# A change to a kernel

A Trainium2 kernel in raw Bass. Each change is traced through the code before it is run; then its result is given, and at the end why.

## The inputs

The reference program's inputs, by name, type and shape:

~~~text
L0_attn_x: float32 [32, 256, 128]
L0_attn_Wq: float32 [512, 128]
L0_attn_Wk: float32 [512, 128]
L0_attn_Wv: float32 [1024, 128]
L0_ffn_w1_w: float32 [512, 128]
L0_ffn_w1_s: float32 [512]
L0_ffn_w2_w: float32 [512, 128]
L0_ffn_w2_s: float32 [512]
L0_ffn_h1_w: float32 [512, 512]
L0_ffn_h1_s: float32 [512]
L0_ffn_h2_w: float32 [512, 512]
L0_ffn_h2_s: float32 [512]
L0_ffn_w3_w: float32 [128, 512]
L0_ffn_w3_s: float32 [128]
~~~

## The kernel

This version passes the check below. Lines that stand in the diff are not repeated here, as marked.

~~~python
from contextlib import ExitStack
import concourse.bass as bass
from concourse import mybir
F32 = mybir.dt.float32
F32R = mybir.dt.float32r
I32 = mybir.dt.int32
ACT = mybir.ActivationFunctionType
ALU = mybir.AluOpType
AX = mybir.AxisListType
P = 128
D = 128
# ... lines 12 to 20 stand in the diff
    H = wv.shape[0] // D
    R = wq.shape[0] // H
    PAIRS = B // 2
    TOK = 2 * N
    TT = TOK // P
    NT = N // P
    J = 2 * H
    VT = TT * H * D // TOK
    x_rows = x.rearrange("(i b) (t p) d -> i p (b t) d", b=2, p=P)
    out_rows = out.rearrange("(i b) (t p) d -> i p (b t) d", b=2, p=P)
    with ExitStack() as ctx:
        def sb(name, shape, dt=F32, at=None):
            return (at or ctx).enter_context(nc.sbuf_tensor(name, shape, dt))
        def sem(name):
            return ctx.enter_context(nc.semaphore(name))
        ident = sb("ident", [P, P])
        minus_half = sb("minus_half", [P, TT])
        NSC = 4 * KC + 2
        scales = sb("scales", [P, NSC])
        lo_max = sb("lo_max", [P, 8])
        lo_flag = sb("lo_flag", [P, 4])
        a_hi, a_lo = (sb(f"a_{s}", [P, H, D], F32R) for s in ("hi", "lo"))
        wv_hi, wv_lo = (sb(f"wv_{s}", [P, H * D], F32R) for s in ("hi", "lo"))
        w1_hi, w1_lo = (sb(f"w1_{s}", [P, HID], F32R) for s in ("hi", "lo"))
        w2_hi, w2_lo = (sb(f"w2_{s}", [P, HID], F32R) for s in ("hi", "lo"))
        h1_hi, h1_lo = (sb(f"h1_{s}", [P, KC, HID], F32R) for s in ("hi", "lo"))
        h2_hi, h2_lo = (sb(f"h2_{s}", [P, KC, HID], F32R) for s in ("hi", "lo"))
        w3_hi, w3_lo = (sb(f"w3_{s}", [P, KC, D], F32R) for s in ("hi", "lo"))
        with ExitStack() as early:
            wq_in = sb("wq_in", [R, H, D], at=early)
            wk_in = sb("wk_in", [R, H, D], at=early)
            wv_in = sb("wv_in", [P, H, D], at=early)
            w1_in = sb("w1_in", [P, KC, D], at=early)
            w2_in = sb("w2_in", [P, KC, D], at=early)
            h1_in = sb("h1_in", [P, KC, HID], at=early)
            h2_in = sb("h2_in", [P, KC, HID], at=early)
            w3_in = sb("w3_in", [P, HID], at=early)
# ... lines 58 to 68 stand in the diff
        at = sb("at", [P, N])
        x1 = sb("x1", [P, TT, D])
        x1t_hi, x1t_lo = (sb(f"x1t_{s}", [P, TOK], F32R) for s in ("hi", "lo"))
        silu_out = sb("silu_out", [P, 2, TOK])
        act32 = sb("act32", [P, RING, TOK])
        odd_hi, odd_lo = (sb(f"odd_{s}", [P, KC, TOK], F32R) for s in ("hi", "lo"))
        even_hi, even_lo = (sb(f"even_{s}", [P, KC, TOK], F32R) for s in ("hi", "lo"))
        yt = sb("yt", [P, TOK])
        y = sb("y", [P, TT, D])
        stats1, stats2 = (sb(f"stats{n}", [P, TT, 6]) for n in (1, 2))
        mv1, mv2 = (sb(f"mv{n}", [P, TT, 2]) for n in (1, 2))
        var_eps1, var_eps2 = (sb(f"var_eps{n}", [P, TT]) for n in (1, 2))
        rstd1, rstd2 = (sb(f"rstd{n}", [P, TT]) for n in (1, 2))
        bank = [ctx.enter_context(nc.psum_tensor(f"bank{n}", [P, 512], F32)) for n in range(8)]
        gp = bank[0:3]
        sc = bank[3:5]
        pt = bank[5:7]
        acc = bank[7]
        T_BANK = [gp[0], gp[1], sc[0], sc[1], gp[2], pt[0], gp[0], gp[1]]
        V_BANK = [pt[1], pt[0], gp[0], gp[1]] * 2
        AT_BANK = [gp[2], gp[2]]
# ... lines 90 to 96 stand in the diff
            "flag_turned", "flag_made", "zeroed", "scales_mm", "scales_ready", "held"))
        s_xin, s_res, s_yfree = sem("x_in_landed"), sem("res_landed"), sem("y_free")
        s_xt_mm, s_xt_hi, s_xt_lo = sem("xt_mm"), sem("xt_hi"), sem("xt_lo")
        s_t_mm, s_t_hi, s_t_lo = sem("t_mm"), sem("t_hi"), sem("t_lo")
        s_v_mm, s_v_hi, s_v_lo = sem("v_mm"), sem("v_hi"), sem("v_lo")
        s_sc, s_max, s_exp, s_inv, s_norm = (sem(n) for n in ("scores", "max", "exp", "inv", "norm"))
        s_pt_mm, s_pt_hi, s_pt_lo, s_pv = (sem(n) for n in ("pt_mm", "pt_hi", "pt_lo", "pv"))
        s_acc, s_at, s_radd = sem("acc_copied"), sem("at_mm"), sem("res_added")
        s_ve1, s_rs1, s_x1 = sem("var_eps1"), sem("rstd1"), sem("x1_ready")
        s_st1, s_mv1, s_st2, s_mv2 = sem("stats1"), sem("mv1"), sem("stats2"), sem("mv2")
        s_x1t_mm, s_x1t_hi, s_x1t_lo = sem("x1t_mm"), sem("x1t_hi"), sem("x1t_lo")
        s_z1, s_z2, s_silu, s_gate = sem("z1"), sem("z2"), sem("silu"), sem("gate")
        s_l2, s_l3 = sem("l2_mm"), sem("l3_mm")
        s_1hi, s_1lo, s_2hi, s_2lo, s_3hi, s_3lo = (
            sem(f"l{n}_{s}") for n in (1, 2, 3) for s in ("hi", "lo"))
        s_l4, s_yt, s_yt_mm, s_yadd = sem("l4_mm"), sem("yt_ready"), sem("yt_mm"), sem("y_added")
        s_ve2, s_rs2, s_y = sem("var_eps2"), sem("rstd2"), sem("y_ready")
        block = ctx.enter_context(nc.Block())
        def steps(eng, step):
            step(0, None, False)
            with eng.Fori(1, PAIRS - 1) as i:
                step(i, i - 1, False)
            step(PAIRS - 1, PAIRS - 2, True)
            step(None, PAIRS - 1, True)
        G_FFN = 4
        PREP = [(a_hi[:, 0:4, :], a_lo[:, 0:4, :]), (a_hi[:, 4:8, :], a_lo[:, 4:8, :]),
                (wv_hi[:, 0:512], wv_lo[:, 0:512]), (wv_hi[:, 512:1024], wv_lo[:, 512:1024]),
                (w1_hi[:, :], w1_lo[:, :]), (w2_hi[:, :], w2_lo[:, :])]
        PREP += [(h1_hi[:, c, :], h1_lo[:, c, :]) for c in range(KC)]
        PREP += [(h2_hi[:, c, :], h2_lo[:, c, :]) for c in range(KC)]
        PREP += [(w3_hi[:, :, :], w3_lo[:, :, :])]
        NPREP = len(PREP)
        def hold(eng, s, value):
            eng.wait_ge(s, value)
            eng.sem_inc(s_held)
        def prep_bank(g, like):
            b = bank[g % 8][:, :]
            return b.rearrange("p (c n) -> p c n", n=D) if len(like.shape) == 3 else b
        @block.sync
        def _(sp):
            sp.dma_start(x_in[:, :, :], x_rows[0]).then_inc(s_xin, 16)
            sp.dma_start(wq_in[:, :, :], wq.rearrange("(h r) d -> r h d", h=H)).then_inc(s_wqk, 16)
            sp.dma_start(wk_in[:, :, :], wk.rearrange("(h r) d -> r h d", h=H)).then_inc(s_wqk, 16)
            sp.dma_start(wv_in[:, :, :], wv.rearrange("(h p) d -> p h d", h=H)).then_inc(s_wv, 16)
            sp.dma_start(w1_in[:, :, :], w1_w.rearrange("(c p) d -> p c d", p=P)).then_inc(s_wf, 16)
            sp.dma_start(w2_in[:, :, :], w2_w.rearrange("(c p) d -> p c d", p=P)).then_inc(s_wf, 16)
            sp.dma_start(h1_in[:, :, :], h1_w.rearrange("(c p) d -> p c d", p=P)).then_inc(s_wf, 16)
            sp.dma_start(h2_in[:, :, :], h2_w.rearrange("(c p) d -> p c d", p=P)).then_inc(s_wf, 16)
            sp.dma_start(w3_in[:, :], w3_w).then_inc(s_wf, 16)
            for n, s in enumerate((w1_s, w2_s, h1_s, h2_s)):
                sp.dma_start(scales_in[n * KC:(n + 1) * KC, :], s.rearrange("(c p) -> c p", p=P)).then_inc(s_wf, 16)
            for n in (4 * KC, 4 * KC + 1):
                sp.dma_start(scales_in[n:n + 1, :], w3_s.rearrange("(a p) -> a p", a=1)).then_inc(s_wf, 16)
            sp.dma_start(res[:, :, :], x_rows[0]).then_inc(s_res, 16)
            def step(i, f, last):
                if i is not None and not last:
                    sp.wait_ge(s_xt_mm, i + 1)
                    sp.dma_start(x_in[:, :, :], x_rows[i + 1]).then_inc(s_xin, 16)
                if f is not None:
                    if i is not None:
                        sp.wait_ge(s_x1, 2 * f + 2)
                        sp.dma_start(res[:, :, :], x_rows[i]).then_inc(s_res, 16)
                    sp.wait_ge(s_y, f + 1)
                    sp.dma_start(out_rows[f], y[:, :, :]).then_inc(s_yfree, 16)
            steps(sp, step)
            sp.wait_ge(s_yfree, 16 * (PAIRS + 1))
        @block.gpsimd
        def _(pool):
            nc.gpsimd.memset(ident[:, :], 0.0).then_inc(s_zero, 1)
            nc.gpsimd.memset(minus_half[:, :], -0.5).then_inc(s_zero, 1)
            nc.gpsimd.memset(y[:, :, :], 0.0).then_inc(s_yfree, 16)
# ... lines 168 to 173 stand in the diff
                                        ALU.subtract).then_inc(s_lo, 1)
            def layer_norm(count, first, n, src, dst, mv, var_eps, rstd, s_mv, s_ve, s_rs, s_out):
                tiles = slice(first, first + n)
                hold(pool, s_mv, (count + 1) * n)
                nc.gpsimd.tensor_scalar(var_eps[:, tiles], mv[:, tiles, 1], EPS, None,
                                        ALU.add).then_inc(s_ve, 1)
                pool.wait_ge(s_ve, count + 1)
                nc.gpsimd.tensor_tensor(rstd[:, tiles], var_eps[:, tiles], minus_half[:, tiles],
                                        ALU.pow).then_inc(s_rs, 1)
                hold(pool, s_rs, count + 1)
                for t in range(first, first + n):
                    last = nc.gpsimd.tensor_scalar(dst[:, t, :], src[:, t, :], mv[:, t, 0:1],
                                                   rstd[:, t:t + 1], ALU.subtract, ALU.mult)
                last.then_inc(s_out, 1)
            def norm1(f, b):
                layer_norm(2 * f + b, NT * b, NT, res, x1, mv1, var_eps1, rstd1, s_mv1, s_ve1, s_rs1, s_x1)
# ... lines 190 to 201 stand in the diff
                    layer_norm(f, 0, TT, x1, y, mv2, var_eps2, rstd2, s_mv2, s_ve2, s_rs2, s_y)
                if i is not None:
                    norm1(i, 0)
            steps(pool, step)
        @block.scalar
        def _(act):
            def copy(dst, src):
                return nc.scalar.activation(dst, src, ACT.Copy)
            for g, (hi, _lo) in enumerate(PREP):
                act.wait_ge(s_prep_mm, g + 1)
                copy(hi, prep_bank(g, hi)).then_inc(s_prep_hi, 1)
            act.wait_ge(s_scales_mm, 1)
            copy(scales[:, :], acc[:, 0:NSC]).then_inc(s_scales, 1)
            act.wait_ge(s_scales, 1)
            def xt_part(i):
                act.wait_ge(s_xt_mm, i + 1)
                copy(xt_hi[:, :], XT_BANK[:, :]).then_inc(s_xt_hi, 1)
            def acc_copy(i, b):
                act.wait_ge(s_pv, i * J + (b + 1) * H)
                if b == 1:
                    act.wait_ge(s_at, 2 * i + 1)
                elif not isinstance(i, int) or i > 0:
                    act.wait_ge(s_at, 2 * i)
# ... lines 225 to 236 stand in the diff
                if j >= RING:
                    act.wait_ge(s_pv, i * J + j - RING + 1)
                copy(pt_hi[:, j % RING, :, :], pt[j % 2].rearrange("p (t n) -> p t n", n=N)).then_inc(s_pt_hi, 1)
# ... lines 240 to 247 stand in the diff
                    for dst in (act32[:, c % RING, :], hi[:, c, :]):
# ... lines 249 to 254 stand in the diff
                    acc_copy(f, 1)
                if i is not None:
                    for h in range(H):
# ... lines 258 to 293 stand in the diff
        @block.vector
        def _(dve):
            def minus(dst, src, hi):
                return nc.vector.tensor_tensor(dst, src, hi.bitcast(F32), ALU.subtract)
            for g, (hi, lo) in enumerate(PREP):
                dve.wait_ge(s_prep_hi, g + 1)
                minus(lo, prep_bank(g, lo), hi).then_inc(s_prep_lo, 1)
            def xt_part(i):
                dve.wait_ge(s_xt_hi, i + 1)
                minus(xt_lo[:, :], XT_BANK[:, :], xt_hi[:, :]).then_inc(s_xt_lo, 1)
            def flag():
                dve.wait_ge(s_prep_lo, NPREP)
                for n, lo in enumerate((w1_lo[:, :], w2_lo[:, :], h1_lo[:, :, :], h2_lo[:, :, :], w3_lo[:, :, :])):
                    nc.vector.tensor_reduce(lo_max[:, n:n + 1], lo.bitcast(F32), AX.X if n < 2 else AX.XY,
                                            ALU.max, apply_absolute_value=True).then_inc(s_lomax, 1)
                dve.wait_ge(s_lomax, 5)
                nc.vector.tensor_reduce(lo_max[:, 5:6], lo_max[:, 0:5], AX.X, ALU.max).then_inc(s_lomax, 1)
                dve.wait_ge(s_flagt, 1)
                nc.vector.tensor_reduce(lo_flag[0:1, 0:1], acc[0:1, 0:P], AX.X, ALU.max).then_inc(s_flag, 1)
            def res_add(i, b):
                dve.wait_ge(s_at, 2 * i + b + 1)
                if b == 0:
                    dve.wait_ge(s_res, 16 * (i + 1))
                half = res[:, NT * b:NT * (b + 1), :]
                nc.vector.tensor_tensor(half, AT_BANK[b][:, 0:N].rearrange("p (t d) -> p t d", d=D), half,
                                        ALU.add).then_inc(s_radd, 1)
                dve.wait_ge(s_radd, 2 * i + b + 1)
                for t in range(NT * b, NT * (b + 1)):
                    nc.vector.bn_stats(stats1[:, t, :], res[:, t, :]).then_inc(s_st1, 1)
                for t in range(NT * b, NT * (b + 1)):
                    hold(dve, s_st1, i * TT + t + 1)
# ... lines 325 to 360 stand in the diff
                for j in range(J):
# ... lines 362 to 369 stand in the diff
                    if j == 0 and f is not None:
                        dve.wait_ge(s_x1t_hi, f + 1)
# ... lines 372 to 396 stand in the diff
                    for t in range(TT):
                        hold(dve, s_st2, f * TT + t + 1)
                        nc.vector.bn_aggr(mv2[:, t, :], stats2[:, t, :]).then_inc(s_mv2, 1)
            steps(dve, step)
        @block.tensor
        def _(pe):
            mm, turn = nc.tensor.matmul, nc.tensor.transpose
            def three(dst, w_hi, w_lo, m_hi, m_lo, start, stop):
                mm(dst, w_hi, m_hi, start=start, stop=False)
                mm(dst, w_hi, m_lo, start=False, stop=False)
                return mm(dst, w_lo, m_hi, start=False, stop=stop)
            def turns(dst, blocks, s_out):
                for n, b in enumerate(blocks):
                    last = turn(dst[:, n * P:(n + 1) * P], b, ident[:, :])
                last.then_inc(s_out, 1)
            def turn_x(i):
                pe.wait_ge(s_xin, 16 * (i + 1))
                turns(XT_BANK, [x_in[:, t, :] for t in range(TT)], s_xt_mm)
            pe.wait_ge(s_wqk, 32)
            for g in range(2):
                for h in range(4):
                    last = mm(bank[g][:, h * D:(h + 1) * D], wq_in[:, 4 * g + h, :], wk_in[:, 4 * g + h, :],
                              start=True, stop=True)
                last.then_inc(s_prep_mm, 1)
            pe.wait_ge(s_ident, 1)
            pe.wait_ge(s_wv, 16)
            for g in range(2):
                turns(bank[2 + g], [wv_in[:, 4 * g + h, :] for h in range(4)], s_prep_mm)
            pe.wait_ge(s_wf, 16 * 11)
            blocks = [[w1_in[:, c, :] for c in range(KC)], [w2_in[:, c, :] for c in range(KC)]]
            for w in (h1_in, h2_in):
                blocks += [[w[:, o, c * P:(c + 1) * P] for o in range(KC)] for c in range(KC)]
            blocks += [[w3_in[:, c * P:(c + 1) * P] for c in range(KC)]]
            for n, b in enumerate(blocks):
                g = G_FFN + n
                if g >= 8:
                    pe.wait_ge(s_prep_lo, g - 7)
                turns(bank[g % 8], b, s_prep_mm)
            pe.wait_ge(s_prep_lo, NPREP)
            turn_x(0)
            turn(acc[:, 0:NSC], scales_in[:, :], ident[0:NSC, 0:NSC]).then_inc(s_scales_mm, 1)
            pe.wait_ge(s_scales, 1)
            pe.wait_ge(s_lomax, 6)
            turn(acc[0:1, 0:P], lo_max[:, 5:6], ident[:, :]).then_inc(s_flagt, 1)
            pe.wait_ge(s_flag, 1)
            any_lo = pe.value_load(lo_flag[0:1, 0:1].bitcast(I32))
            def layer(o, dst, w_hi, w_lo, m_hi, m_lo, s_parts, f, with_lo):
                n = len(w_hi)
                for c in range(n):
                    if s_parts is not None and o == 0:
                        pe.wait_ge(s_parts, f * KC + c + 1)
                    mm(dst, w_hi[c], m_hi[c], start=(c == 0), stop=False)
                    last = mm(dst, w_hi[c], m_lo[c], start=False, stop=(c == n - 1 and not with_lo))
                    if with_lo:
                        last = mm(dst, w_lo[c], m_hi[c], start=False, stop=(c == n - 1))
                return last
            def either(emit):
                with pe.If(any_lo):
# ... lines 455 to 465 stand in the diff
                            pe.wait_ge(s_v_lo, i * VT + VT - 1 + n)
                        if n >= 3:
                            m = (n - 3) // 2
# ... lines 469 to 478 stand in the diff
                          [w_lo[:, c, cols] for c in range(KC)], [m_hi[:, c, :] for c in range(KC)],
                          [m_lo[:, c, :] for c in range(KC)], s_parts, f, with_lo).then_inc(s_out, 1)
            def layer4(f, with_lo):
                pe.wait_ge(s_3hi, f * KC + 2)
                layer(0, L4_BANK[:, :], [w3_hi[:, c, :] for c in range(KC)], [w3_lo[:, c, :] for c in range(KC)],
                      [odd_hi[:, c, :] for c in range(KC)], [odd_lo[:, c, :] for c in range(KC)],
                      s_3lo, f, with_lo).then_inc(s_l4, 1)
# ... lines 486 to 497 stand in the diff
                        pe.wait_ge(s_v_lo, i * VT + v - 3)
                    rows = slice((v // 2) * P, (v // 2 + 1) * P)
                    cols = slice((v % 2) * 512, (v % 2 + 1) * 512)
                    three(V_BANK[v][:, :], xt_hi[:, rows], xt_lo[:, rows], wv_hi[:, cols], wv_lo[:, cols],
                          True, True).then_inc(s_v_mm, 1)
            def scores(i, j):
                b, h = j // H, j % H
                if j < H:
                    pe.wait_ge(s_t_lo, i * H + max(h + 1, j + 3 if j < 2 else 0))
                if j >= 2:
                    pe.wait_ge(s_exp, i * J + j - 1)
                for nt in range(NT):
                    q = slice(b * N + nt * P, b * N + (nt + 1) * P)
                    m = slice(b * N, (b + 1) * N)
                    last = three(sc[j % 2][:, nt * N:(nt + 1) * N], t_hi[:, h, q], t_lo[:, h, q],
                                 xt_hi[:, m], xt_lo[:, m], True, True)
                last.then_inc(s_sc, 1)
            def turn_prob(i, j):
                pe.wait_ge(s_norm, i * J + j + 1)
                if j < 2:
# ... lines 518 to 524 stand in the diff
                pe.wait_ge(s_pt_lo, i * J + j + 1)
                if j == 0:
                    pe.wait_ge(s_v_lo, (i + 1) * VT)
                if j == H:
                    pe.wait_ge(s_acc, 2 * i + 1)
                for mt in range(NT):
                    v = slice(h * D, (h + 1) * D)
                    last = three(acc[:, b * N:(b + 1) * N], v_hi[:, b * NT + mt, v], v_lo[:, b * NT + mt, v],
                                 pt_hi[:, j % RING, mt, :], pt_lo[:, j % RING, mt, :],
                                 h == 0 and mt == 0, h == H - 1 and mt == NT - 1)
                last.then_inc(s_pv, 1)
# ... lines 536 to 541 stand in the diff
                if f is not None:
                    if i is not None:
# ... lines 544 to 583 stand in the diff
        "L0_ffn_w2_s", "L0_ffn_h1_w", "L0_ffn_h1_s", "L0_ffn_h2_w", "L0_ffn_h2_s", "L0_ffn_w3_w", "L0_ffn_w3_s"]
def kernel(**inputs):
    import numpy as np
    import concourse.bacc as bacc
    from concourse.bass_utils import run_bass_kernel_spmd
    nc = bacc.Bacc("TRN2", target_bir_lowering=False, num_devices=1)
    arrays, args = {}, []
    for name in _INS:
        a = np.ascontiguousarray(inputs[name])
        arrays[f"in_{name}"] = a
        args.append(nc.dram_tensor(f"in_{name}", a.shape, mybir.dt.from_np(a.dtype), kind="ExternalInput").ap())
    shape = arrays["in_L0_attn_x"].shape
    args.append(nc.dram_tensor("out_x", shape, F32, kind="ExternalOutput").ap())
    layer_kernel(nc, *args)
    r = run_bass_kernel_spmd(nc, [arrays], core_ids=[0])
    return r.results[0]["out_x"]
~~~

## The check

Each version is built for the chip and then run in the instruction-level simulator with its race detector on. The run must end, and the outputs must be finite and agree with the reference within bounds. A version can fail by a data race, a semaphore race, a deadlock, NaN or inf, wrong values, a read of memory that it has not written, or a refusal by the build. The simulator fills memory that was never written with NaN and refuses most reads of bytes that still belong to an earlier tile. The race detector takes semaphore waits and drains, with what follows from them, as order. Queue order serves between TensorE's matmuls and transposes, except in the row-tile case below; on another engine it does not order a compute instruction's write after an earlier compute instruction's read, whatever the distance. It also counts as data races, when nothing orders them, two engines on one PSUM bank and 32-partition quadrant, reads included; two matmuls from different row tiles of one tiling mode into one bank and quadrant; and two Pool instructions in which different Q7 cores both read or both write the same 16 partitions, the cores being counted from each operand's start partition. A wait on an engine's compute instruction covers its earlier compute instructions. Most reads of SBUF or PSUM bytes last written under another tensor's name are refused, padding included.

## Change 1, to the kernel above

~~~diff
--- before.py
+++ after.py
@@ -12,9 +12,10 @@
 HID = 512
 KC = HID // P
 EPS = 1e-5
-LEAD = 2
+LEAD = 3
+PRING = 4
 RING = 3
-L1_SLOT, L2_SLOT, L3_SLOT, L4_SLOT = 2, 6, 10, 13
+L1_SLOT, L2_SLOT, L3_SLOT, L4_SLOT = 2, 6, 10, 14
 AT0_SLOT = 12
 def layer_kernel(nc, x, wq, wk, wv, w1_w, w1_s, w2_w, w2_s, h1_w, h1_s, h2_w, h2_s, w3_w, w3_s, out):
     B, N, _ = x.shape
@@ -58,11 +59,11 @@
             scales_in = sb("scales_in", [NSC, P], at=early)
         t_hi, t_lo = (sb(f"t_{s}", [P, H, TOK], F32R) for s in ("hi", "lo"))
         v_hi, v_lo = (sb(f"v_{s}", [P, TT, H * D], F32R) for s in ("hi", "lo"))
-        prob = sb("prob", [P, RING, NT, N])
+        prob = sb("prob", [P, PRING, NT, N])
         pt_hi, pt_lo = (sb(f"pt_{s}", [P, RING, NT, N], F32R) for s in ("hi", "lo"))
-        neg_max = sb("neg_max", [P, RING, NT])
-        total = sb("total", [P, RING, NT])
-        inv_total = sb("inv_total", [P, RING, NT])
+        neg_max = sb("neg_max", [P, PRING, NT])
+        total = sb("total", [P, PRING, NT])
+        inv_total = sb("inv_total", [P, PRING, NT])
         x_in = sb("x_in", [P, TT, D])
         res = sb("res", [P, TT, D])
         xt_hi, xt_lo = (sb(f"xt_{s}", [P, TOK], F32R) for s in ("hi", "lo"))
@@ -90,7 +91,7 @@
         L1_BANK = [gp[n % 3] for n in range(2 * KC)]
         L2_BANK = [gp[2], gp[0], gp[1], gp[2]]
         L3_BANK = [gp[0], gp[1], gp[2], gp[0]]
-        L4_BANK, YT_BANK, XT_BANK, X1T_BANK = gp[1], gp[0], gp[1], gp[2]
+        L4_BANK, YT_BANK, XT_BANK, X1T_BANK = gp[1], gp[2], gp[1], gp[2]
         (s_wqk, s_wv, s_wf, s_ident, s_prep_mm, s_prep_hi, s_prep_lo, s_lomax, s_flagt, s_flag,
          s_zero, s_scales_mm, s_scales, s_held) = (sem(n) for n in (
             "wqk_in", "wv_in", "wf_in", "ident_made", "prep_mm", "prep_hi", "prep_lo", "lomax_made",
@@ -168,6 +169,11 @@
             pool.wait_ge(s_zero, 1)
             nc.gpsimd.affine_select(out=ident[:, :], in_=ident[:, :], compare_op=ALU.not_equal, fill=1.0,
                                     base=0, pattern=[[-1, P]], channel_multiplier=1).then_inc(s_ident, 1)
+            def norm(i, j):
+                pool.wait_ge(s_inv, i * J + j + 1)
+                nc.gpsimd.tensor_tensor(prob[:, j % PRING, :, :], prob[:, j % PRING, :, :],
+                                        inv_total[:, j % PRING, :].unsqueeze(2).to_broadcast([P, NT, N]),
+                                        ALU.mult).then_inc(s_norm, 1)
             def lo_part(f, c, hi, lo, s_in, s_lo):
                 pool.wait_ge(s_in, f * KC + c + 1)
                 nc.gpsimd.tensor_tensor(lo[:, c, :], act32[:, c % RING, :], hi[:, c, :].bitcast(F32),
@@ -190,12 +196,19 @@
             def step(i, f, last):
                 if f is not None:
                     norm1(f, 1)
-                if f is not None:
-                    for c in range(KC):
+                if i is not None:
+                    for j in range(LEAD - 1):
+                        norm(i, j)
+                for j in range(J):
+                    if i is not None and j + LEAD - 1 < J:
+                        norm(i, j + LEAD - 1)
+                    if f is None:
+                        continue
+                    for c in {L1_SLOT + 1: (0, 1), L1_SLOT + 2: (2, 3)}.get(j, ()):
                         lo_part(f, c, odd_hi, odd_lo, s_1hi, s_1lo)
-                    for c in range(KC):
+                    for c in {L2_SLOT: (0,), L2_SLOT + 1: (1, 2), L2_SLOT + 2: (3,)}.get(j, ()):
                         lo_part(f, c, even_hi, even_lo, s_2hi, s_2lo)
-                    for c in range(KC):
+                    for c in {L3_SLOT: (0,), L3_SLOT + 1: (1, 2), L3_SLOT + 2: (3,)}.get(j, ()):
                         lo_part(f, c, odd_hi, odd_lo, s_3hi, s_3lo)
                 if f is not None:
                     pool.wait_ge(s_yfree, 16 * (f + 1))
@@ -225,12 +238,12 @@
                 copy(at[:, :], acc[:, b * N:(b + 1) * N]).then_inc(s_acc, 1)
             def exp(i, j):
                 act.wait_ge(s_max, i * J + j + 1)
-                if j >= RING:
-                    act.wait_ge(s_pt_mm, i * J + j - RING + 1)
+                if j >= PRING:
+                    act.wait_ge(s_pt_mm, i * J + j - PRING + 1)
                 for nt in range(NT):
-                    last = nc.scalar.activation(prob[:, j % RING, nt, :], sc[j % 2][:, nt * N:(nt + 1) * N],
-                                                ACT.Exp, bias=neg_max[:, j % RING, nt:nt + 1],
-                                                accum_out=total[:, j % RING, nt:nt + 1])
+                    last = nc.scalar.activation(prob[:, j % PRING, nt, :], sc[j % 2][:, nt * N:(nt + 1) * N],
+                                                ACT.Exp, bias=neg_max[:, j % PRING, nt:nt + 1],
+                                                accum_out=total[:, j % PRING, nt:nt + 1])
                 last.then_inc(s_exp, 1)
             def pt_part(i, j):
                 act.wait_ge(s_pt_mm, i * J + j + 1)
@@ -240,8 +253,8 @@
             def v_part(i, v):
                 act.wait_ge(s_v_mm, i * VT + v + 1)
                 copy(v_hi[:, v // 2, (v % 2) * 512:(v % 2 + 1) * 512], V_BANK[v][:, :]).then_inc(s_v_hi, 1)
-            def gelus(f, banks, n_scale, hi, s_mm, s_out, s_lo):
-                for c in range(KC):
+            def gelus(f, chunks, banks, n_scale, hi, s_mm, s_out, s_lo):
+                for c in chunks:
                     act.wait_ge(s_mm, f * KC + c + 1)
                     if c >= RING:
                         act.wait_ge(s_lo, f * KC + c - RING + 1)
@@ -249,6 +262,13 @@
                         last = nc.scalar.activation(dst, banks[c][:, :], ACT.Gelu,
                                                     scale=scales[:, n_scale * KC + c:n_scale * KC + c + 1])
                     last.then_inc(s_out, 1)
+            def silus(f, chunks):
+                for c in chunks:
+                    act.wait_ge(s_z1, f * KC + c + 1)
+                    if c >= 2:
+                        act.wait_ge(s_gate, f * KC + c - 1)
+                    nc.scalar.activation(silu_out[:, c % 2, :], L1_BANK[2 * c][:, :], ACT.Silu,
+                                         scale=scales[:, c:c + 1]).then_inc(s_silu, 1)
             xt_part(0)
             def step(i, f, last):
                 if f is not None:
@@ -258,36 +278,33 @@
                         act.wait_ge(s_t_mm, i * H + h + 1)
                         copy(t_hi[:, h, :], T_BANK[h][:, :]).then_inc(s_t_hi, 1)
                     for v in range(VT):
-                        if v < LEAD:
-                            exp(i, v)
+                        if v % 2 == 0 and v < 2 * LEAD:
+                            exp(i, v // 2)
                         v_part(i, v)
                 for j in range(J):
+                    second = j in (L1_SLOT + 1, L2_SLOT + 1, L3_SLOT + 1) and f is not None
                     if i is not None:
-                        if j + LEAD < J:
+                        pt_part(i, j)
+                        if j + LEAD < J and not second:
                             exp(i, j + LEAD)
-                        pt_part(i, j)
                     if j == 0 and f is not None:
                         act.wait_ge(s_x1t_mm, f + 1)
                         copy(x1t_hi[:, :], X1T_BANK[:, :]).then_inc(s_x1t_hi, 1)
                     if i is not None and j == H + 1:
                         acc_copy(i, 0)
-                    if f is None:
-                        continue
-                    if j == L1_SLOT:
-                        for c in range(KC):
-                            act.wait_ge(s_z1, f * KC + c + 1)
-                            if c >= 2:
-                                act.wait_ge(s_gate, f * KC + c - 1)
-                            nc.scalar.activation(silu_out[:, c % 2, :], L1_BANK[2 * c][:, :], ACT.Silu,
-                                                 scale=scales[:, c:c + 1]).then_inc(s_silu, 1)
-                    if j == L2_SLOT:
-                        gelus(f, L2_BANK, 2, even_hi, s_l2, s_2hi, s_2lo)
-                    if j == L3_SLOT:
-                        gelus(f, L3_BANK, 3, odd_hi, s_l3, s_3hi, s_3lo)
-                    if j == L4_SLOT:
-                        act.wait_ge(s_l4, f + 1)
-                        nc.scalar.activation(yt[:, :], L4_BANK[:, :], ACT.Copy,
-                                             scale=scales[:, 4 * KC:4 * KC + 1]).then_inc(s_yt, 1)
+                    if f is not None:
+                        if j in (L1_SLOT, L1_SLOT + 1):
+                            silus(f, (0, 1) if j == L1_SLOT else (2, 3))
+                        if j in (L2_SLOT, L2_SLOT + 1):
+                            gelus(f, (0, 1) if j == L2_SLOT else (2, 3), L2_BANK, 2, even_hi, s_l2, s_2hi, s_2lo)
+                        if j in (L3_SLOT, L3_SLOT + 1):
+                            gelus(f, (0, 1) if j == L3_SLOT else (2, 3), L3_BANK, 3, odd_hi, s_l3, s_3hi, s_3lo)
+                        if j == L4_SLOT:
+                            act.wait_ge(s_l4, f + 1)
+                            nc.scalar.activation(yt[:, :], L4_BANK[:, :], ACT.Copy,
+                                                 scale=scales[:, 4 * KC:4 * KC + 1]).then_inc(s_yt, 1)
+                    if i is not None and j + LEAD < J and second:
+                        exp(i, j + LEAD)
                 if i is not None and not last:
                     xt_part(i + 1)
             steps(act, step)
@@ -325,36 +342,44 @@
                     nc.vector.bn_aggr(mv1[:, t, :], stats1[:, t, :]).then_inc(s_mv1, 1)
             def row_max(i, j):
                 dve.wait_ge(s_sc, i * J + j + 1)
-                nc.vector.tensor_reduce(neg_max[:, j % RING, :], sc[j % 2].rearrange("p (t m) -> p t m", m=N),
+                nc.vector.tensor_reduce(neg_max[:, j % PRING, :], sc[j % 2].rearrange("p (t m) -> p t m", m=N),
                                         AX.X, ALU.max, negate=True).then_inc(s_max, 1)
             def inverse(i, j):
                 dve.wait_ge(s_exp, i * J + j + 1)
-                nc.vector.reciprocal(inv_total[:, j % RING, :], total[:, j % RING, :]).then_inc(s_inv, 1)
-            def norm(i, j):
-                dve.wait_ge(s_inv, i * J + j + 1)
-                for nt in range(NT):
-                    last = nc.vector.tensor_scalar(prob[:, j % RING, nt, :], prob[:, j % RING, nt, :],
-                                                   inv_total[:, j % RING, nt:nt + 1], None, ALU.mult)
-                last.then_inc(s_norm, 1)
+                nc.vector.reciprocal(inv_total[:, j % PRING, :], total[:, j % PRING, :]).then_inc(s_inv, 1)
             def l1_hi(f, c):
                 dve.wait_ge(s_gate, f * KC + c + 1)
                 nc.vector.tensor_copy(odd_hi[:, c, :], act32[:, c % RING, :]).then_inc(s_1hi, 1)
             xt_part(0)
             flag()
+            def gates(f, chunks):
+                for c in chunks:
+                    dve.wait_ge(s_silu, f * KC + c + 1)
+                    dve.wait_ge(s_z2, f * KC + c + 1)
+                    if c >= RING:
+                        dve.wait_ge(s_1lo, f * KC + c - RING + 1)
+                    nc.vector.scalar_tensor_tensor(
+                        out=act32[:, c % RING, :], in0=L1_BANK[2 * c + 1][:, :], scalar=scales[:, KC + c:KC + c + 1],
+                        in1=silu_out[:, c % 2, :], op0=ALU.mult, op1=ALU.mult).then_inc(s_gate, 1)
+                    if c >= 1:
+                        l1_hi(f, c - 1)
+                if KC - 1 in chunks:
+                    l1_hi(f, KC - 1)
             def step(i, f, last):
                 if i is not None:
                     for h in range(H):
                         dve.wait_ge(s_t_hi, i * H + h + 1)
                         minus(t_lo[:, h, :], T_BANK[h][:, :], t_hi[:, h, :]).then_inc(s_t_lo, 1)
-                    for j in range(LEAD):
-                        row_max(i, j)
+                    row_max(i, 0)
+                    row_max(i, 1)
                 if f is not None:
                     res_add(f, 1)
                 if i is not None:
                     for v in range(VT):
-                        if v < LEAD:
-                            inverse(i, v)
-                            norm(i, v)
+                        if v == 3:
+                            row_max(i, 2)
+                        if v in (2, 4):
+                            inverse(i, v // 2 - 1)
                         dve.wait_ge(s_v_hi, i * VT + v + 1)
                         cols = slice((v % 2) * 512, (v % 2 + 1) * 512)
                         minus(v_lo[:, v // 2, cols], V_BANK[v][:, :], v_hi[:, v // 2, cols]).then_inc(s_v_lo, 1)
@@ -362,8 +387,8 @@
                     if i is not None:
                         if j + LEAD < J:
                             row_max(i, j + LEAD)
-                            inverse(i, j + LEAD)
-                            norm(i, j + LEAD)
+                        if j + LEAD - 1 < J:
+                            inverse(i, j + LEAD - 1)
                         dve.wait_ge(s_pt_hi, i * J + j + 1)
                         minus(pt_lo[:, j % RING, :, :], pt[j % 2].rearrange("p (t n) -> p t n", n=N),
                               pt_hi[:, j % RING, :, :]).then_inc(s_pt_lo, 1)
@@ -372,25 +397,14 @@
                         minus(x1t_lo[:, :], X1T_BANK[:, :], x1t_hi[:, :]).then_inc(s_x1t_lo, 1)
                     if j == AT0_SLOT and i is not None:
                         res_add(i, 0)
-                    if j == L1_SLOT and f is not None:
-                        for c in range(KC):
-                            dve.wait_ge(s_silu, f * KC + c + 1)
-                            dve.wait_ge(s_z2, f * KC + c + 1)
-                            if c >= RING:
-                                dve.wait_ge(s_1lo, f * KC + c - RING + 1)
-                            nc.vector.scalar_tensor_tensor(
-                                out=act32[:, c % RING, :], in0=L1_BANK[2 * c + 1][:, :], scalar=scales[:, KC + c:KC + c + 1],
-                                in1=silu_out[:, c % 2, :], op0=ALU.mult, op1=ALU.mult).then_inc(s_gate, 1)
-                            if c >= 1:
-                                l1_hi(f, c - 1)
-                        l1_hi(f, KC - 1)
+                    if j in (L1_SLOT, L1_SLOT + 1) and f is not None:
+                        gates(f, (0,) if j == L1_SLOT else (1, 2, 3))
+                if i is not None and not last:
+                    xt_part(i + 1)
                 if f is not None:
                     dve.wait_ge(s_yt_mm, f + 1)
                     nc.vector.tensor_tensor(x1[:, :, :], YT_BANK.rearrange("p (t d) -> p t d", d=D), x1[:, :, :],
                                             ALU.add).then_inc(s_yadd, 1)
-                if i is not None and not last:
-                    xt_part(i + 1)
-                if f is not None:
                     dve.wait_ge(s_yadd, f + 1)
                     for t in range(TT):
                         nc.vector.bn_stats(stats2[:, t, :], x1[:, t, :]).then_inc(s_st2, 1)
@@ -455,11 +469,11 @@
                     emit(True)
                 with pe.Else():
                     emit(False)
-            def layer1(i, f, with_lo):
-                for o in range(KC):
-                    cols = slice(o * P, (o + 1) * P)
-                    for which, (hi, lo, s_out) in enumerate(((w1_hi, w1_lo, s_z1), (w2_hi, w2_lo, s_z2))):
-                        n = 2 * o + which
+            def layer1(i, f, products, with_lo):
+                for n in products:
+                        o = n // 2
+                        cols = slice(o * P, (o + 1) * P)
+                        hi, lo, s_out = (w2_hi, w2_lo, s_z2) if n % 2 else (w1_hi, w1_lo, s_z1)
                         if n == 0:
                             pe.wait_ge(s_x1t_lo, f + 1)
                         if n in (0, 1) and i is not None:
@@ -469,10 +483,11 @@
                             pe.wait_ge(s_gate if (n - 3) % 2 else s_silu, f * KC + m + 1)
                         layer(o, L1_BANK[n][:, :], [hi[:, cols]], [lo[:, cols]], [x1t_hi[:, :]],
                               [x1t_lo[:, :]], None, f, with_lo).then_inc(s_out, 1)
-            def layer23(f, banks, w_hi, w_lo, m_hi, m_lo, s_prior, n_prior, s_parts, s_free, s_out, with_lo):
-                pe.wait_ge(s_prior, f * KC + n_prior)
-                for o in range(KC):
+            def layer23(f, chunks, banks, w_hi, w_lo, m_hi, m_lo, s_prior, n_prior, s_parts, s_free, s_out, with_lo):
+                for o in chunks:
                     cols = slice(o * P, (o + 1) * P)
+                    if o == 0:
+                        pe.wait_ge(s_prior, f * KC + n_prior)
                     if o == KC - 1:
                         pe.wait_ge(s_free, f * KC + 1)
                     layer(o, banks[o][:, :], [w_hi[:, c, cols] for c in range(KC)],
@@ -486,12 +501,14 @@
             def project_t(i):
                 pe.wait_ge(s_xt_lo, i + 1)
                 for h in range(H):
+                    if h == 4:
+                        pe.wait_ge(s_t_lo, i * H + 1)
                     if h >= 6:
                         pe.wait_ge(s_t_lo, i * H + h - 5)
                     three(T_BANK[h][:, :], a_hi[:, h, :], a_lo[:, h, :], xt_hi[:, :], xt_lo[:, :],
                           True, True).then_inc(s_t_mm, 1)
-            def project_v(i):
-                for v in range(VT):
+            def project_v(i, tiles):
+                for v in tiles:
                     if 1 <= v < 4:
                         pe.wait_ge(s_t_lo, i * H + 5 + v)
                     if v >= 4:
@@ -518,7 +535,7 @@
                     pe.wait_ge(s_v_lo, i * VT + 6 - j)
                 else:
                     pe.wait_ge(s_pt_lo, i * J + j - 1)
-                turns(pt[j % 2], [prob[:, j % RING, nt, mt * P:(mt + 1) * P]
+                turns(pt[j % 2], [prob[:, j % PRING, nt, mt * P:(mt + 1) * P]
                                   for mt in range(NT) for nt in range(NT)], s_pt_mm)
             def times_v(i, j):
                 b, h = j // H, j % H
@@ -536,6 +553,18 @@
             def turn_attention(i, b):
                 pe.wait_ge(s_acc, 2 * i + b + 1)
                 turns(AT_BANK[b], [at[:, t * P:(t + 1) * P] for t in range(NT)], s_at)
+            def ffn_part(i, f, j):
+                if j in (L1_SLOT, L1_SLOT + 1):
+                    n = range(0, 3) if j == L1_SLOT else range(3, 2 * KC)
+                    either(lambda w: layer1(i, f, n, w))
+                if j in (L2_SLOT, L2_SLOT + 1):
+                    o = (0, 1) if j == L2_SLOT else (2, 3)
+                    either(lambda w: layer23(f, o, L2_BANK, h1_hi, h1_lo, odd_hi, odd_lo, s_gate, 3, s_1lo, s_2hi, s_l2, w))
+                if j in (L3_SLOT, L3_SLOT + 1):
+                    o = (0, 1) if j == L3_SLOT else (2, 3)
+                    either(lambda w: layer23(f, o, L3_BANK, h2_hi, h2_lo, even_hi, even_lo, s_2hi, 2, s_2lo, s_3hi, s_l3, w))
+                if j == L4_SLOT:
+                    either(lambda w: layer4(f, w))
             def step(i, f, last):
                 if i is not None:
                     project_t(i)
@@ -544,40 +573,38 @@
                         pe.wait_ge(s_t_lo, i * H + 5)
                     turn_attention(f, 1)
                 if i is not None:
-                    for j in range(LEAD):
-                        scores(i, j)
-                    project_v(i)
+                    scores(i, 0)
+                    scores(i, 1)
+                    project_v(i, range(0, 4))
+                    scores(i, 2)
+                    project_v(i, range(4, VT))
                 for j in range(J):
                     if i is not None:
                         if j + LEAD < J:
                             scores(i, j + LEAD)
                         turn_prob(i, j)
+                        if j == J - 1 and not last:
+                            if f is not None:
+                                pe.wait_ge(s_yt, f + 1)
+                            turn_x(i + 1)
                         if j >= 2:
                             times_v(i, j - 2)
                     if f is not None:
                         if j == 0:
                             pe.wait_ge(s_x1, 2 * f + 2)
                             turns(X1T_BANK, [x1[:, t, :] for t in range(TT)], s_x1t_mm)
-                        if j == L1_SLOT:
-                            either(lambda w: layer1(i, f, w))
-                        if j == L2_SLOT:
-                            either(lambda w: layer23(f, L2_BANK, h1_hi, h1_lo, odd_hi, odd_lo, s_gate, 3, s_1lo, s_2hi, s_l2, w))
-                        if j == L3_SLOT:
-                            either(lambda w: layer23(f, L3_BANK, h2_hi, h2_lo, even_hi, even_lo, s_2hi, 2, s_2lo, s_3hi, s_l3, w))
-                        if j == L4_SLOT:
-                            either(lambda w: layer4(f, w))
+                        ffn_part(i, f, j)
                     if j == AT0_SLOT and i is not None:
                         if f is not None:
                             pe.wait_ge(s_3hi, f * KC + 3)
                         turn_attention(i, 0)
-                if i is not None:
-                    times_v(i, J - 2)
-                if f is not None:
+                if f is not None:
+                    if i is not None:
+                        pe.wait_ge(s_radd, 2 * i + 1)
                     pe.wait_ge(s_yt, f + 1)
                     turns(YT_BANK, [yt[:, t * P:(t + 1) * P] for t in range(TT)], s_yt_mm)
                 if i is not None:
-                    if not last:
-                        turn_x(i + 1)
+                    times_v(i, J - 2)
                     times_v(i, J - 1)
             steps(pe, step)
 _INS = ["L0_attn_x", "L0_attn_Wq", "L0_attn_Wk", "L0_attn_Wv", "L0_ffn_w1_w", "L0_ffn_w1_s", "L0_ffn_w2_w",
~~~

### Trace

1. Hunks in order.
- Constants: LEAD 3, PRING 4, L4_SLOT 14.
- Buffers: `prob`, `neg_max`, `total`, `inv_total` get PRING slots; `pt_hi/pt_lo` stay at RING.
- Banks: YT_BANK moves from gp[0] to gp[2].
- Pool: `norm(i, j)` is added and `lo_part` calls are spread over the j loop.
- ACT: `exp` uses PRING; `gelus`/`silus` take chunks; `pt_part` goes first; `exp` is late in "second" slots.
- DVE: `norm` is removed; `inverse` lags; `gates` is split; `xt_part(i+1)` moves ahead of the YT add.
- PE: `layer1`/`layer23` are split; `project_t` waits at h=4; `project_v` takes tiles; `turn_x` moves to j=15; YT turns gain an `s_radd` wait and precede `times_v(J-2)`.

2. Prob ring. Is slot j%4 free when `exp(i,j)` writes it? It waits `s_pt_mm` for i*J+j-3, so `turn_prob(j-4)` is done. That turn waited `s_norm`, and norm waited `s_inv`, so the readers of `total` and `inv_total` are also done. At i's first four slots, ACT has already passed `pt_part(i-1,15)`, which waited on `s_pt_mm` 16*i. `neg_max`: `row_max(j)` waits `s_sc`, and for j>=2 `scores(j)` waited for `exp(j-2)`; slot reuse is four back. For j<2, DVE has passed `inverse(i-1,15)`, which waited for exp 15. Closed.

3. Pool norm operands. `prob` and the broadcast `inv_total` are in SBUF, as are all of them; Pool touches no PSUM. All start at partition 0, so each core keeps its own partitions. Writers come first: exp writes `prob`, `inverse` writes `inv_total`, and `s_inv` covers both. Legal.

4. Lead-in, i given. PE: scores 0, 1, V tiles 0..3, scores 2, V tiles 4..7. `scores(2)` needs `s_exp` +1, which ACT gives at v=0 from `row_max(0)`. DVE at v=2 needs exp 0; at v=3 `row_max(2)` needs scores 2; at v=4 `inverse(1)` needs exp 1, which ACT did at v=2. ACT at v=4 does `exp(2)` after DVE v=3. No cycle.

5. Slot 3, could it deadlock? PE products 3..7 need silu 1, gate 1, silu 2, gate 2, silu 3. ACT does chunks 2, 3 before `exp(6)`. DVE at j=3 does `row_max(6)`, `inverse(5)` (exp 5 came at ACT j=2), then gates 1, 2, 3. Gate 3 waits `s_1lo` +1: Pool at j=3 does `norm(5)`, then `lo_part(0)` after `l1_hi(0)`, emitted with gate 1. `exp(6)` is wanted only by `inverse(6)` at DVE j=4 and `scores(8)` at PE j=5. Closes.

6. Slots 7 and 11. ACT's gelu c=3 waits for lo 0, which Pool does at j=6 or j=10 after `norm(8)` or `norm(12)`. Those need exp 8 and exp 12, done at ACT j=5 and j=9. PE's o=3 waits `s_free` +1, chunk 0 of the same layer, done one slot earlier. `act32` slot 0 between layers is guarded by PE's waits for all four lo parts at o=0. Closes.

7. `turn_x(i+1)` at j=15 writes gp[1]. Last user is L4, read by ACT's `yt` copy; `pe.wait_ge(s_yt, f + 1)` covers it. With f None the last user is V_BANK[7], covered by `times_v(i,0)` waiting `s_v_lo` for (i+1)*8. The `xt_hi` overwrite follows `s_xt_mm`, after `scores(15)` in TensorE order. ACT reaches the `yt` copy at j=14 after layer4 at PE j=14, so no cycle.

8. YT_BANK on gp[2], writes before. Earlier users are L3_BANK[2], read by ACT before `s_yt`, and AT_BANK[0], read by `res_add(i,0)`. The new `pe.wait_ge(s_radd, 2 * i + 1)` covers the latter. Closed on that side.

9. YT_BANK on gp[2], writes after. The reader is DVE's `tensor_tensor(x1, YT_BANK..., x1)` with `s_yadd`. The next writer in steps with i is `project_t` h=4, T_BANK[4]=gp[2]. It waits `s_t_lo` i*H+1, an instruction later than the add on DVE, so it is ordered. `turn_attention(f,1)` then waits `s_t_lo` i*H+5.

10. The final `step(None, PAIRS - 1, True)` has no `project_t`, and `if i is not None` skips the `s_t_lo` wait. PE goes straight to `turn_attention(PAIRS-1, 1)`, whose bank is AT_BANK[1] = gp[2]. Is DVE's add of f=PAIRS-2 ordered before it? The only wait is `pe.wait_ge(s_acc, 2 * i + b + 1)` with i=PAIRS-1, b=1, giving 2*PAIRS.

11. Following that wait: ACT's `acc_copy(PAIRS-1,1)` waits `s_pv` PAIRS*J and `s_at` 2*PAIRS-1. `s_pv` comes from `times_v(15)`, whose DVE wait is `s_pt_lo` PAIRS*J, from the subtraction at DVE j=15. In DVE's queue that stands before `dve.wait_ge(s_yt_mm, f + 1)` and the add. `s_at` is PE's own slot 12. PE's tail waits, `s_radd` 2i+1 and `s_yt`, are also earlier than the add. No PE wait on `s_yadd` or on anything after the add appears on this path.

12. So in the last step TensorE writes columns 0..255 of gp[2] while DVE's read of columns 0..511 of the same bank is unordered with it. With YT on gp[0] the next writer in that step was layer1 n=0, behind `s_x1t_lo`, which DVE issues after the add; the move lost that. The Trainium skill's PSUM page says a TensorE write and a VectorE read on one bank and quadrant must be kept apart by a semaphore. Two `times_v` calls and a copy stand between them in time, so values may well come out right, yet that is duration, not order.

13. Other tail accesses: `pt_hi` reuse is covered by `acc_copy(f,1)` waiting for all `s_pv`; `acc` by `s_v_lo`, whose v parts follow `acc_copy` on ACT. `res` is reloaded after `s_x1` 2f+2. These close.

14. Weighing: rings, slots and semaphore cycles close; no operand is illegal. The one fault is the gp[2] conflict between the YT add and the last attention turn, present on every schedule as missing order. The forecast is a data race report.

Verdict before the run: it fails with a data race (chance of passing: 5 in 100).

### Result

The version failed with a data race.

~~~text
PsumBankConflict: PSUM bank conflict (core 0): PE WRITE(bank2) and the earlier DVE READ(bank2) both use PSUM bank 2, partitions 0-31, and nothing orders them: the earlier instruction is DVE instruction #1479 and engine PE is only synchronized with DVE instructions through #1478.
Prior Instruction I-1763 : DVE TensorTensor wait:S[yt_mm]>=15 out=[dt.float32@x1_set:[[512, 128], [1, 512]]] in=[dt.float32@bank2_set:[[512, 128], [1, 512]], dt.float32@x1_set:[[512, 128], [1, 512]]] op=AluOpType.add  update:S[y_added]++1
Current Instruction I-3895 :  PE Matmult wait:S[acc_copied]>=32 out=[dt.float32@bank2_set:[[512, 128], [1, 128]]] in=[dt.float32@ident_set:[[128, 128], [1, 128]], dt.float32@at_set:[[256, 128], [1, 128]]] start_tensor_calc=True stop_tensor_calc=True is_transpose=True tile_size=(128, 128) tile_position=(0, 0) 
~~~

## Trying a fix

Steps 10 to 12 found this fault: bank2 is gp[2], DVE #1479 is the add behind yt_mm 15, and the PE Matmult behind acc_copied 32 is the last attention turn. The repair supplies a wait on `s_yadd` where `i` is None.

~~~diff
--- before.py
+++ after.py
@@ -572,4 +572,6 @@
                     if i is not None:
                         pe.wait_ge(s_t_lo, i * H + 5)
+                    else:
+                        pe.wait_ge(s_yadd, f)
                     turn_attention(f, 1)
                 if i is not None:
~~~

In the final step `f` is 15, and `s_yadd` reaches 15 with the add named in the message, so the turn follows its read. That add needs only YT turns issued earlier on PE, so no cycle arises. The sixteenth increment needs later YT turns and is ordered after the wait. The other steps keep their waits. A fault in the final FFN could still be hidden, but its bank waits close when recounted. Chance of passing: 93 in 100.

The patched version passed the check.

The pass confirms that the final `turn_attention` lacked only an order after the YT add, since the patch adds nothing else; it was not run on a chip. The patch cures the fault and keeps every line of the change. It gives up the overlap of that one turn with the add. The wait could also stand in `turn_attention` just before its `turns`, for that call only; that form was not run.

## Why change 1 failed

The deciding rule is the check's: two engines on one PSUM bank and 32-partition quadrant need an order, reads included and whichever columns they touch. Before the change, `pe.wait_ge(s_x1t_lo, f + 1)` held the next writer of the YT bank, gp[0], in the last step. On a chip, two `times_v` calls and the `at` copy stand between the YT turns and the last attention turn, but none of them waits for the add. Whether the accesses would meet was not measured; if they do, the Trainium skill's PSUM page gives a collision error and wrong data for the read.

The trace in hindsight. Steps 10 to 12 decided the case, and the run bore them out: in the last step no wait of TensorE ahead of the last attention turn reaches the add. Step 9's claim that the steps with `i` are ordered fits the pass, because the patched version adds a wait only for `i` None. The trace named no second fault, and none showed after the repair.

To carry over. When a PSUM user moves to another bank, find that bank's next access by another engine, reads included, in every peeled step as well, above all the drain step where the stage whose waits gave the order is skipped.
